# A change to a kernel

A Trainium2 kernel in Tile for eight cores. Each change is traced through the code before it is run; then its result is given, and at the end why.

## The inputs

From the reference program:

~~~python
kernel_name = 'mk_flamingo_gated_d1_seqx_r4_c3582e'
~~~

The reference program's inputs, by name, type and shape, before any split over the cores:

~~~text
x: bfloat16 [16, 256, 512]
ctx_1024: bfloat16 [16, 256, 256]
fside_BxSx2_0: bfloat16 [16, 256, 2]
g_xattn: bfloat16 [1]
g_ffn: bfloat16 [1]
L0_xattn_Wq: bfloat16 [512, 512]
L0_xattn_Wkv: bfloat16 [256, 1024]
L0_xattn_Wout: bfloat16 [512, 512]
L0_xattn_bout: bfloat16 [512]
L0_ffn_gate_w: bfloat16 [512, 8]
L0_ffn_up_w: bfloat16 [512, 2048]
L0_ffn_down_w: bfloat16 [2048, 512]
L0_ffn_expert_weight: bfloat16 [512, 512]
L0_ffn_ln_gamma: bfloat16 [512]
L0_ffn_ln_beta: bfloat16 [512]
~~~

## The kernel

This version passes the check below.

~~~python
import numpy as np
import ml_dtypes
import concourse.bass as bass
from concourse import mybir
from contextlib import ExitStack
BF = mybir.dt.bfloat16
F32 = mybir.dt.float32
ACT = mybir.ActivationFunctionType
OP = mybir.AluOpType
ENG = mybir.EngineType
NB = 2
NTOK = 256
EPS = 1e-5
def input_shard_spec():
    m = ("core_a", "core_b", "hbm")
    return {
        "x": (m, None, None),
        "ctx_1024": (m, None, None),
        "fside_BxSx2_0": (m, None, None),
    }
def _consts():
    cols = {}
    parts = []
    n = 0
    def put(name, a):
        nonlocal n
        a = np.asarray(a, np.float32)
        full = np.zeros((128, a.shape[1]), np.float32)
        full[: a.shape[0]] = a
        cols[name] = (n, n + a.shape[1])
        parts.append(full)
        n += a.shape[1]
    d = np.arange(128)
    put("ident", np.eye(128))
    freq = 10000.0 ** (-np.arange(4) / 4.0)
    f = np.zeros((2, 128))
    for i in range(128):
        r = i % 16
        f[r // 8, i] = freq[(r % 8) // 2] / (2 * np.pi) * (-1.0 if r % 2 == 0 else 1.0)
    rows = []
    rest = f.copy()
    for _ in range(3):
        h = rest.astype(ml_dtypes.bfloat16).astype(np.float64)
        rows.append(h)
        rest = rest - h
    fs = np.concatenate(rows + [np.zeros((2, 128))], 0)
    fc = fs.copy()
    fc[6, :] = 0.25
    put("fsin", fs)
    put("fcos", fc)
    even = ((d // 16) % 2 == 0).astype(np.float32)
    put("mask", np.stack([even, 1 - even], 1))
    return np.concatenate(parts, 1).astype(ml_dtypes.bfloat16), cols
def kernel(tc, ins, outs):
    nc = tc.nc
    out = outs[0]
    cdata, cc_ = _consts()
    cdram = nc.inline_tensor(cdata, name="consts_d")
    NCOL = cdata.shape[1]
    groups = [list(range(8))]
    with ExitStack() as st:
        P1 = st.enter_context(tc.tile_pool(name="one", bufs=1))
        PW = st.enter_context(tc.tile_pool(name="work", bufs=2))
        PP = st.enter_context(tc.tile_pool(name="probs", bufs=4))
        PS_L = st.enter_context(tc.tile_pool(name="psl", bufs=2, space=bass.MemoryType.PSUM))
        PS_M = st.enter_context(tc.tile_pool(name="psm", bufs=3, space=bass.MemoryType.PSUM))
        PS_1 = st.enter_context(tc.tile_pool(name="ps1", bufs=1, space=bass.MemoryType.PSUM))
        cst = P1.tile([128, NCOL], BF, name="cst")
        x = [P1.tile([128, 2, 512], BF, name=f"x{b}") for b in range(NB)]
        cx = [P1.tile([128, 2, 256], BF, name=f"cx{b}") for b in range(NB)]
        pos = P1.tile([128, NB, 2, 2], BF, name="pos")
        wq = P1.tile([128, 4, 512], BF, name="wq")
        wk = P1.tile([128, 2, 512], BF, name="wk")
        wv = P1.tile([128, 2, 512], BF, name="wv")
        wo = P1.tile([128, 4, 512], BF, name="wo")
        we = P1.tile([128, 4, 512], BF, name="we")
        wg = P1.tile([128, 4, 8], BF, name="wg")
        wu = [P1.tile([128, 4, 1024], BF, name=f"wu{i}") for i in range(2)]
        wd = [P1.tile([128, 8, 512], BF, name=f"wd{i}") for i in range(2)]
        gx = P1.tile([128, 1], BF, name="gx")
        gf = P1.tile([128, 1], BF, name="gf")
        bo = P1.tile([128, 512], BF, name="bo")
        gam = P1.tile([128, 512], BF, name="gam")
        bet = P1.tile([128, 512], BF, name="bet")
        def bc(ap):
            return ap.unsqueeze(0).to_broadcast([128] + list(ap.shape))
        def rows(ap):
            return ap.rearrange("(k p) n -> p k n", p=128)
        ld = nc.sync.dma_start
        kvv = rows(ins["L0_xattn_Wkv"])
        ld(out=cx[0][:], in_=rows(ins["ctx_1024"][0]))
        ld(out=x[0][:], in_=rows(ins["x"][0]))
        nc.scalar.dma_start(out=pos[:], in_=ins["fside_BxSx2_0"].rearrange("b (t p) d -> p b t d", p=128))
        nc.scalar.dma_start(out=cst[:], in_=cdram[:, :])
        ld(out=wk[:], in_=kvv[:, :, 0:512])
        ld(out=wq[:], in_=rows(ins["L0_xattn_Wq"]))
        ld(out=wv[:], in_=kvv[:, :, 512:1024])
        ld(out=cx[1][:], in_=rows(ins["ctx_1024"][1]))
        ld(out=x[1][:], in_=rows(ins["x"][1]))
        ld(out=gx[:], in_=bc(ins["g_xattn"][:]))
        ld(out=bo[:], in_=bc(ins["L0_xattn_bout"][:]))
        ld(out=wo[:], in_=rows(ins["L0_xattn_Wout"]))
        ld(out=wg[:], in_=rows(ins["L0_ffn_gate_w"]))
        ld(out=we[:], in_=rows(ins["L0_ffn_expert_weight"]))
        upv = rows(ins["L0_ffn_up_w"])
        dnv = rows(ins["L0_ffn_down_w"])
        for i in range(2):
            ld(out=wu[i][:], in_=upv[:, :, i * 1024:(i + 1) * 1024])
        ld(out=gf[:], in_=bc(ins["g_ffn"][:]))
        ld(out=gam[:], in_=bc(ins["L0_ffn_ln_gamma"][:]))
        ld(out=bet[:], in_=bc(ins["L0_ffn_ln_beta"][:]))
        for i in range(2):
            ld(out=wd[i][:], in_=dnv[:, 8 * i:8 * i + 8])
        def C(name):
            a, b = cc_[name]
            return cst[:, a:b]
        ident = C("ident")
        maskf = P1.tile([128, 2], F32, name="maskf")
        mhalf = P1.tile([128, 8], F32, name="mhalf")
        nc.gpsimd.memset(mhalf[:], -0.5)
        pos8 = P1.tile([128, NB, 2, 8], BF, name="pos8")
        nc.gpsimd.memset(pos8[:], 1.0)
        Va = P1.tile([128, NB, 2, 32, 17], BF, name="Va")
        nc.gpsimd.memset(Va[:, :, :, :, 16:17], 1.0)
        wqs = P1.tile([128, 4, 512], BF, name="wqs")
        wks = P1.tile([128, 2, 512], BF, name="wks")
        sint = P1.tile([128, NB, NTOK], BF, name="sint")
        cost = P1.tile([128, NB, NTOK], BF, name="cost")
        posT = P1.tile([8, NB * NTOK], BF, name="posT")
        MAGIC = 12582912.0
        xnT = P1.tile([128, NB, 4, NTOK], BF, name="xnT")
        cT = P1.tile([128, NB, 2, NTOK], BF, name="cT")
        QT = P1.tile([128, NB, 4, NTOK], BF, name="QT")
        KM = P1.tile([128, NB, 4, 2, NTOK], BF, name="KM")
        aT = P1.tile([128, NB, 4, NTOK], BF, name="aT")
        x2 = P1.tile([128, NB, 2, 512], F32, name="x2")
        xnT2 = P1.tile([128, NB, 4, NTOK], BF, name="xnT2")
        ysend = P1.tile([128, NB, 2, 512], BF, name="ysend")
        hT = P1.tile([128, 16, NTOK], BF, name="hT")
        recv = [[P1.tile([128, 8, 512], BF, name=f"recv{b}{t}") for t in range(2)] for b in range(NB)]
        tgx = P1.tile([128, 1], F32, name="tgx")
        tgf = P1.tile([128, 1], F32, name="tgf")
        gamt = P1.tile([128, 512], BF, name="gamt")
        bett = P1.tile([128, 512], F32, name="bett")
        bot = P1.tile([128, 512], F32, name="bot")
        vcopy = nc.vector.tensor_copy
        def acopy(o, i):
            nc.scalar.activation(o, i, ACT.Copy)
        def mmtile(shape, dt, name):
            return PS_M.tile(shape, dt, name=name, tag="mm")
        def swap(dst, src):
            for c in range(2):
                nc.gpsimd.tensor_copy(dst.rearrange("p k (i c) -> p k i c", c=2)[:, :, :, c],
                                      src.rearrange("p k (i c) -> p k i c", c=2)[:, :, :, 1 - c])
        def tables():
            for i in range(3):
                vcopy(pos8[:, :, :, 2 * i:2 * i + 2], pos[:])
            pp = mmtile([8, NB, 2, 128], BF, "pp")
            for b in range(NB):
                for t in range(2):
                    nc.tensor.transpose(pp[:, b, t, :], pos8[:, b, t, :], ident)
            vcopy(posT[:], pp[:].rearrange("p b t c -> p (b t c)"))
            for fn, tab in (("fcos", cost), ("fsin", sint)):
                tp = mmtile([128, NB * NTOK], F32, "tp")
                nc.tensor.matmul(tp[:], C(fn)[0:8, :], posT[:], start=True, stop=True)
                rn = PW.tile([128, NB * NTOK], F32, name="rn", tag="fw")
                nc.vector.tensor_scalar(rn[:], tp[:], MAGIC, MAGIC, OP.add, OP.subtract)
                rr = PW.tile([128, NB * NTOK], F32, name="rr", tag="fy")
                nc.vector.tensor_tensor(rr[:], tp[:], rn[:], OP.subtract)
                nc.scalar.activation(tab[:].rearrange("p b n -> p (b n)"), rr[:], ACT.Sin, scale=6.2831845)
        def layernorm_stats(src, nt, tag):
            st_ = PW.tile([128, nt, 6], F32, name="st", tag=tag + "st")
            mv = PW.tile([128, nt, 2], F32, name="mv", tag=tag + "mv")
            for t in range(nt):
                nc.vector.bn_stats(st_[:, t, :], src(t))
                nc.vector.bn_aggr(mv[:, t, :], st_[:, t, :])
            ve = PW.tile([128, nt], F32, name="ve", tag=tag + "ve")
            rs = PW.tile([128, nt], F32, name="rs", tag=tag + "rs")
            nc.gpsimd.tensor_scalar(ve[:], mv[:, :, 1], EPS, None, OP.add)
            nc.gpsimd.tensor_tensor(rs[:], ve[:], mhalf[:, 0:nt], OP.pow)
            return mv, rs
        def transposes(dst, src, n, cp):
            tp_ = mmtile([128, n, 128], BF, "tp_")
            for k in range(n):
                nc.tensor.transpose(tp_[:, k, :], src[:, k * 128:(k + 1) * 128], ident)
            cp(dst, tp_[:])
        def ctx_front(b):
            tp_ = mmtile([128, 2, NTOK], BF, "tpc")
            for t in range(2):
                for k in range(2):
                    nc.tensor.transpose(tp_[:, k, t * 128:(t + 1) * 128], cx[b][:, t, k * 128:(k + 1) * 128], ident)
            acopy(cT[:, b], tp_[:])
        fr = {}
        def x_stats(b):
            mv, rs = layernorm_stats(lambda t: x[b][:, t, :], 2, "l1")
            fr[b] = []
            for t in range(2):
                xn = PW.tile([128, 512], BF, name="xn")
                nc.vector.tensor_scalar(xn[:], x[b][:, t, :], mv[:, t, 0:1], rs[:, t:t + 1], OP.subtract, OP.mult)
                fr[b].append(xn)
        def x_front(b, t):
            transposes(xnT[:, b, :, t * 128:(t + 1) * 128], fr[b][t], 4, vcopy)
        def rope(wa, wb, nk, rhs, b, t):
            pr = mmtile([128, 2, NTOK], F32, "pr")
            for w_, o in ((wa, 0), (wb, 1)):
                for k in range(nk):
                    nc.tensor.matmul(pr[:, o, :], w_[:, k, t * 128:(t + 1) * 128], rhs[:, b, k, :],
                                     start=(k == 0), stop=(k == nk - 1))
            t1 = PW.tile([128, NTOK], BF, name="t1")
            t2 = PW.tile([128, NTOK], BF, name="t2")
            nc.vector.tensor_tensor(t1[:], pr[:, 0, :], cost[:, b, :], OP.mult)
            nc.vector.tensor_tensor(t2[:], pr[:, 1, :], sint[:, b, :], OP.mult)
            return t1, t2
        def k_proj(b, t):
            t1, t2 = rope(wk, wks, 2, cT, b, t)
            kk = PW.tile([128, NTOK], BF, name="kk")
            nc.vector.tensor_tensor(kk[:], t1[:], t2[:], OP.add)
            for e in range(2):
                nc.vector.tensor_scalar(KM[:, b, t, e, :], kk[:], maskf[:, e:e + 1], None, OP.mult)
        def q_proj(b, t):
            t1, t2 = rope(wq, wqs, 4, xnT, b, t)
            nc.vector.tensor_tensor(QT[:, b, t, :], t1[:], t2[:], OP.add)
        def v_proj(b, kt):
            pv = mmtile([128, 512], F32, "pv")
            for k in range(2):
                nc.tensor.matmul(pv[:], cT[:, b, k, kt * 128:(kt + 1) * 128], wv[:, k, :], start=(k == 0), stop=(k == 1))
            acopy(Va[:, b, kt, :, 0:16], pv[:].rearrange("p (h c) -> p h c", c=16))
        U_ps = {}
        an_ = {}
        def scores(b, t, e):
            lg = [PS_L.tile([128, 2, 2, NTOK], F32, name="lg", tag="lg") for _ in range(2)]
            for kt in range(2):
                for j in range(4):
                    r = slice(32 * j, 32 * j + 32)
                    nc.tensor.matmul(lg[j // 2][:, j % 2, kt, :], KM[r, b, t, e, kt * 128:(kt + 1) * 128], QT[r, b, t, :],
                                     start=True, stop=True, tile_position=(32 * j, 0))
            prs = []
            for jp in range(2):
                pr = PP.tile([128, 2, 2, NTOK], BF, name="pr_", tag="P")
                nc.scalar.activation(pr[:], lg[jp][:], ACT.Exp, scale=0.25)
                prs.append(pr)
            return prs
        def weigh(b, t, e, prs):
            if e == 0:
                U_ps[b, t] = PS_1.tile([128, 2, 8, 17], F32, name="U", tag="U")
            U = U_ps[b, t]
            for j in range(4):
                hh = 2 * j + e
                for qt in range(2):
                    for kt in range(2):
                        nc.tensor.matmul(U[:, qt, hh, :], prs[j // 2][:, j % 2, kt, qt * 128:(qt + 1) * 128],
                                         Va[:, b, kt, 8 * t + hh, :], start=(kt == 0), stop=(kt == 1),
                                         skip_group_check=True)
            if e == 1:
                R = PW.tile([128, 2, 8], F32, name="R")
                nc.vector.reciprocal(R[:], U[:, :, :, 16])
                an = PW.tile([128, 2, 8, 16], BF, name="an")
                nc.vector.tensor_tensor(an[:], U[:, :, :, 0:16], R[:].unsqueeze(3).to_broadcast([128, 2, 8, 16]), OP.mult)
                an_[b, t] = an
        def attn_T(b, t):
            tp_ = mmtile([128, NTOK], BF, "tpa")
            for qt in range(2):
                nc.tensor.transpose(tp_[:, qt * 128:(qt + 1) * 128], an_[b, t][:, qt].rearrange("p h c -> p (h c)"), ident)
            vcopy(aT[:, b, t, :], tp_[:])
        def prep(b):
            for t in range(2):
                nc.gpsimd.tensor_tensor(x2[:, b, t, :], x[b][:, t, :], bot[:], OP.add)
        def out_proj(b, t):
            po = mmtile([128, 512], F32, "po")
            for k in range(4):
                nc.tensor.matmul(po[:], aT[:, b, k, t * 128:(t + 1) * 128], wo[:, k, :], start=(k == 0), stop=(k == 3))
            nc.vector.scalar_tensor_tensor(x2[:, b, t, :], po[:], tgx[:, 0:1], x2[:, b, t, :], OP.mult, OP.add)
            mv, rs = layernorm_stats(lambda _: x2[:, b, t, :], 1, "l2")
            xn = PW.tile([128, 512], BF, name="xn2")
            nc.vector.tensor_scalar(xn[:], x2[:, b, t, :], mv[:, 0, 0:1], rs[:, 0:1], OP.subtract, OP.mult)
            fr[b, t] = xn
        def mid(b, t):
            transposes(xnT2[:, b, :, t * 128:(t + 1) * 128], fr[b, t], 4, vcopy)
            nc.gpsimd.tensor_tensor(x2[:, b, t, :], x2[:, b, t, :], bett[:], OP.add)
        Es = {}
        def expert(b, t):
            tk = slice(t * 128, (t + 1) * 128)
            pg = mmtile([128, 8], F32, "pg")
            for k in range(4):
                nc.tensor.matmul(pg[:], xnT2[:, b, k, tk], wg[:, k, :], start=(k == 0), stop=(k == 3))
            m8 = PW.tile([128, 8], F32, name="m8")
            nc.vector.max(m8[:], pg[:])
            s2 = PW.tile([128, 1], F32, name="s2")
            nc.vector.tensor_tensor(s2[:], m8[:, 0:1], m8[:, 1:2], OP.add)
            pe = mmtile([128, 512], F32, "pe")
            for k in range(4):
                nc.tensor.matmul(pe[:], xnT2[:, b, k, tk], we[:, k, :], start=(k == 0), stop=(k == 3))
            es = PW.tile([128, 512], F32, name="es", tag="fw")
            nc.scalar.activation(es[:], pe[:], ACT.Copy, scale=s2[:, 0:1])
            Es[b, t] = es
        def up(b, m2):
            ph = mmtile([128, 2, NTOK], F32, "ph")
            for mm in range(2):
                m = 2 * m2 + mm
                for k in range(4):
                    nc.tensor.matmul(ph[:, mm, :], wu[m // 8][:, k, (m % 8) * 128:(m % 8 + 1) * 128], xnT2[:, b, k, :],
                                     start=(k == 0), stop=(k == 3))
            r = PW.tile([128, 2, NTOK], BF, name="r")
            if b == 0:
                nc.vector.tensor_scalar(r[:], ph[:], 0.0, None, OP.max)
                nc.gpsimd.tensor_tensor(hT[:, 2 * m2:2 * m2 + 2, :], r[:], r[:], OP.mult)
            else:
                nc.scalar.activation(r[:], ph[:], ACT.Relu)
                nc.vector.tensor_tensor(hT[:, 2 * m2:2 * m2 + 2, :], r[:], r[:], OP.mult)
        pd_ = {}
        def down(b, t, part):
            if part == 0:
                pd_[b, t] = mmtile([128, 512], F32, "pd")
            pd = pd_[b, t]
            for k in range(8 * part, 8 * part + 8):
                nc.tensor.matmul(pd[:], hT[:, k, t * 128:(t + 1) * 128], wd[k // 8][:, k % 8, :],
                                 start=(k == 0), stop=(k == 15))
            if part == 0:
                return
            y = PW.tile([128, 512], F32, name="y", tag="fy")
            nc.vector.tensor_tensor(y[:], pd[:], Es[b, t][:], OP.add)
            mv, rs = layernorm_stats(lambda _: y[:], 1, "l3")
            yn = PW.tile([128, 512], BF, name="yn")
            nc.vector.tensor_scalar(yn[:], y[:], mv[:, 0, 0:1], rs[:, 0:1], OP.subtract, OP.mult)
            y2 = PW.tile([128, 512], BF, name="y2")
            nc.vector.tensor_tensor(y2[:], yn[:], gamt[:], OP.mult)
            nc.vector.tensor_tensor(ysend[:, b, t, :], y2[:], x2[:, b, t, :], OP.add)
        def send(b, t):
            rv = recv[b][t]
            with tc.collective(replica_groups=groups, shared_outs=[rv[:]], sems=1) as cc:
                (rs_,) = cc.sems
                inc = cc.remote_dma_broadcast_einops(rv[:], ysend[:, b, t, :], remote_sem=rs_, repeat="R p f -> S p R f")
                cc.wait_inc(rs_, inc, acquire=[rv[:]])
            ov = out.rearrange("(r b) (t p) d -> b t p r d", b=NB, p=128)
            nc.sync.dma_start(out=ov[b, t], in_=rv[:])
        with tc.manual_schedule(engines={ENG.PE}):
            swap(wks[:], wk[:])
            swap(wqs[:], wq[:])
            vcopy(maskf[:], C("mask"))
            tables()
            ctx_front(0)
            x_stats(0)
            k_proj(0, 0)
            x_front(0, 0)
            x_front(0, 1)
            q_proj(0, 0)
            nc.scalar.activation(tgx[:], gx[:], ACT.Tanh)
            nc.scalar.activation(tgf[:], gf[:], ACT.Tanh)
            nc.gpsimd.tensor_scalar(bot[:], bo[:], tgx[:, 0:1], None, OP.mult)
            prep(0)
            nc.gpsimd.tensor_scalar(gamt[:], gam[:], tgf[:, 0:1], None, OP.mult)
            nc.gpsimd.tensor_scalar(bett[:], bet[:], tgf[:, 0:1], None, OP.mult)
            prep(1)
            def attention(b, fill):
                prev = None
                for s in range(8):
                    t, e = s // 2, s % 2
                    prs = scores(b, t, e)
                    if prev is not None:
                        weigh(b, *prev)
                    for f in fill[s]:
                        f()
                    if prev is not None and prev[1] == 1:
                        attn_T(b, prev[0])
                    prev = (t, e, prs)
                weigh(b, *prev)
            L = lambda f, *a: (lambda: f(*a))
            fill0 = [
                [L(v_proj, 0, 0), L(v_proj, 0, 1), L(k_proj, 0, 1)],
                [L(q_proj, 0, 1), L(ctx_front, 1)],
                [L(k_proj, 0, 2), L(x_stats, 1), L(q_proj, 0, 2)],
                [L(k_proj, 0, 3), L(q_proj, 0, 3)],
                [L(x_front, 1, 0), L(x_front, 1, 1), L(k_proj, 1, 0)],
                [L(q_proj, 1, 0), L(v_proj, 1, 0), L(v_proj, 1, 1)],
                [L(k_proj, 1, 1), L(q_proj, 1, 1)],
                [L(k_proj, 1, 2), L(q_proj, 1, 2)],
            ]
            attention(0, fill0)
            fill1 = [
                [L(attn_T, 0, 3), L(k_proj, 1, 3), L(q_proj, 1, 3)],
                [L(out_proj, 0, 0), L(out_proj, 0, 1)],
                [L(mid, 0, 0), L(mid, 0, 1), L(up, 0, 0)],
                [L(up, 0, 1), L(up, 0, 2)],
                [L(up, 0, 3), L(up, 0, 4)],
                [L(up, 0, 5), L(up, 0, 6)],
                [L(up, 0, 7), L(expert, 0, 0)],
                [L(expert, 0, 1), L(down, 0, 0, 0)],
            ]
            attention(1, fill1)
            attn_T(1, 3)
            down(0, 0, 1)
            send(0, 0)
            out_proj(1, 0)
            out_proj(1, 1)
            down(0, 1, 0)
            down(0, 1, 1)
            send(0, 1)
            mid(1, 0)
            mid(1, 1)
            for m2 in range(8):
                up(1, m2)
            expert(1, 0)
            expert(1, 1)
            down(1, 0, 0)
            down(1, 0, 1)
            send(1, 0)
            down(1, 1, 0)
            down(1, 1, 1)
            send(1, 1)
~~~

## The check

Each version is built for the chip and then run in the instruction-level simulator with its race detector on. The run must end, and the outputs must be finite and agree with the reference within bounds. A version can fail by a data race, a semaphore race, a deadlock, NaN or inf, wrong values, a read of memory that it has not written, or a refusal by the build. The simulator fills memory that was never written with NaN and refuses most reads of bytes that still belong to an earlier tile. Tile gives a tile its slot at its first write; tiles of one tag take their slots in the order in which the code first writes them, while other ready work may be reordered; a deadlock over slots is found when the kernel is built. The race detector takes semaphore waits and drains, with what follows from them, as order. Queue order serves between TensorE's matmuls and transposes, except in the row-tile case below; on another engine it does not order a compute instruction's write after an earlier compute instruction's read, whatever the distance. It also counts as data races, when nothing orders them, two engines on one PSUM bank and 32-partition quadrant, reads included; two matmuls from different row tiles of one tiling mode into one bank and quadrant; and two Pool instructions in which different Q7 cores both read or both write the same 16 partitions, the cores being counted from each operand's start partition. A wait on an engine's compute instruction covers its earlier compute instructions. Most reads of SBUF or PSUM bytes last written under another tensor's name are refused, padding included.

## Change 1, to the kernel above

~~~diff
--- before.py
+++ after.py
@@ -225,6 +225,65 @@
             for k in range(2):
                 nc.tensor.matmul(pv[:], cT[:, b, k, kt * 128:(kt + 1) * 128], wv[:, k, :], start=(k == 0), stop=(k == 1))
             acopy(Va[:, b, kt, :, 0:16], pv[:].rearrange("p (h c) -> p h c", c=16))
+        Rall = P1.tile([128, NB, 4, 2, 8], F32, name="Rall")
+        ones1 = P1.tile([128, 1], BF, name="ones1")
+        nc.gpsimd.memset(ones1[:], 1.0)
+        LO, HI = 2.0 ** -64, 2.0 ** 64
+        def guard_flag(b):
+            Rb = Rall[:, b].rearrange("p t q h -> p (t q h)")
+            c = PW.tile([128, 64], F32, name="gc")
+            nc.vector.tensor_scalar(c[:], Rb, LO, HI, OP.max, OP.min)
+            bad = PW.tile([128, 64], BF, name="gbad")
+            bs = PW.tile([128, 1], F32, name="gbs")
+            nc.vector.scalar_tensor_tensor(bad[:], c[:], 1.0, Rb, OP.mult, OP.not_equal, accum_out=bs[:])
+            bb = PW.tile([128, 1], BF, name="gbb")
+            vcopy(bb[:], bs[:])
+            pf = mmtile([1, 1], F32, "pf")
+            nc.tensor.matmul(pf[:], bb[:], ones1[:], start=True, stop=True)
+            fl = PW.tile([1, 1], mybir.dt.int32, name="gfl")
+            vcopy(fl[:], pf[:])
+            return fl
+        def guard(b, fl):
+            rv = nc.values_load(fl[0:1, 0:1], engines=(ENG.PE, ENG.Activation, ENG.DVE, ENG.Pool, ENG.SP), min_val=0, max_val=8192)
+            with tc.If(rv > 0):
+                with tc.For_i(0, 4, 1) as t:
+                    qf = PW.tile([128, NTOK], BF, name="qf", tag="qf")
+                    vcopy(qf[:], QT[:, b, bass.ds(t, 1), :].rearrange("p o n -> p (o n)"))
+                    kf = PW.tile([128, 2, NTOK], BF, name="kf", tag="kf")
+                    vcopy(kf[:], KM[:, b, bass.ds(t, 1), :, :].rearrange("p o e n -> p (o e) n"))
+                    vf = PW.tile([128, 2, 8, 17], BF, name="vf", tag="vf")
+                    vcopy(vf[:], Va[:, b, :, bass.ds(t * 8, 8), :])
+                    for qt in range(2):
+                        qs = slice(qt * 128, qt * 128 + 128)
+                        U = PS_1.tile([128, 8, 17], F32, name="Uf", tag="U")
+                        for hh in range(8):
+                            j, e = hh // 2, hh % 2
+                            r = slice(32 * j, 32 * j + 32)
+                            ps = mmtile([128, NTOK], F32, "fs")
+                            nc.tensor.matmul(ps[:], qf[r, qs], kf[r, e, :],
+                                             start=True, stop=True, tile_position=(32 * j, 0))
+                            mx = PW.tile([128, 1], F32, name="fmx")
+                            nc.vector.tensor_reduce(mx[:], ps[:], mybir.AxisListType.X, OP.max)
+                            nm = PW.tile([128, 1], F32, name="fnm")
+                            nc.vector.tensor_scalar(nm[:], mx[:], -0.25, None, OP.mult)
+                            pr = PW.tile([128, NTOK], BF, name="fpr", tag="fpr")
+                            nc.scalar.activation(pr[:], ps[:], ACT.Exp, bias=nm[:], scale=0.25)
+                            pt = mmtile([128, 2, 128], BF, "fpt")
+                            for kt in range(2):
+                                nc.tensor.transpose(pt[:, kt, :], pr[:, kt * 128:kt * 128 + 128], ident)
+                            ptc = PW.tile([128, 2, 128], BF, name="fptc", tag="fptc")
+                            vcopy(ptc[:], pt[:])
+                            for kt in range(2):
+                                nc.tensor.matmul(U[:, hh, :], ptc[:, kt, :],
+                                                 vf[:, kt, hh, :],
+                                                 start=(kt == 0), stop=(kt == 1), skip_group_check=True)
+                        R = PW.tile([128, 8], F32, name="fR")
+                        nc.vector.reciprocal(R[:], U[:, :, 16])
+                        an = PW.tile([128, 8, 16], BF, name="fan")
+                        nc.vector.tensor_tensor(an[:], U[:, :, 0:16], R[:].unsqueeze(2).to_broadcast([128, 8, 16]), OP.mult)
+                        tp_ = mmtile([128, 128], BF, "ftp")
+                        nc.tensor.transpose(tp_[:], an[:].rearrange("p h c -> p (h c)"), ident)
+                        vcopy(aT[:, b, bass.ds(t, 1), qs].rearrange('p o n -> p (o n)'), tp_[:])
         U_ps = {}
         an_ = {}
         def scores(b, t, e):
@@ -252,10 +311,10 @@
                                          Va[:, b, kt, 8 * t + hh, :], start=(kt == 0), stop=(kt == 1),
                                          skip_group_check=True)
             if e == 1:
-                R = PW.tile([128, 2, 8], F32, name="R")
-                nc.vector.reciprocal(R[:], U[:, :, :, 16])
+                R = Rall[:, b, t]
+                nc.vector.reciprocal(R, U[:, :, :, 16])
                 an = PW.tile([128, 2, 8, 16], BF, name="an")
-                nc.vector.tensor_tensor(an[:], U[:, :, :, 0:16], R[:].unsqueeze(3).to_broadcast([128, 2, 8, 16]), OP.mult)
+                nc.vector.tensor_tensor(an[:], U[:, :, :, 0:16], R.unsqueeze(3).to_broadcast([128, 2, 8, 16]), OP.mult)
                 an_[b, t] = an
         def attn_T(b, t):
             tp_ = mmtile([128, NTOK], BF, "tpa")
@@ -376,9 +435,10 @@
                 [L(k_proj, 1, 2), L(q_proj, 1, 2)],
             ]
             attention(0, fill0)
+            FL = []
             fill1 = [
-                [L(attn_T, 0, 3), L(k_proj, 1, 3), L(q_proj, 1, 3)],
-                [L(out_proj, 0, 0), L(out_proj, 0, 1)],
+                [L(attn_T, 0, 3), L(k_proj, 1, 3), L(q_proj, 1, 3), lambda: FL.append(guard_flag(0))],
+                [lambda: guard(0, FL[0]), L(out_proj, 0, 0), L(out_proj, 0, 1)],
                 [L(mid, 0, 0), L(mid, 0, 1), L(up, 0, 0)],
                 [L(up, 0, 1), L(up, 0, 2)],
                 [L(up, 0, 3), L(up, 0, 4)],
@@ -388,6 +448,8 @@
             ]
             attention(1, fill1)
             attn_T(1, 3)
+            FL.append(guard_flag(1))
+            guard(1, FL[1])
             down(0, 0, 1)
             send(0, 0)
             out_proj(1, 0)
~~~

### Trace

1. The hunks, in order.
- Hunk 1 adds `Rall` (512 bytes per partition) and `ones1` with its memset.
- Hunk 1 also adds `guard_flag`, which uses small PW tiles and one PSUM tile `pf` under tag `mm`.
- Hunk 1 also adds `guard`: a `values_load` on five engines, `tc.If`, and a `For_i` of 4 trips. It has PW tiles, `fs`, `fpt` and `ftp` under tag `mm`, and `Uf` under tag `U` of PS_1.
- Hunk 2 makes `R` a slice of `Rall` in `weigh`.
- Hunk 3 puts `guard_flag(0)` at the end of `fill1[0]` and `guard(0, FL[0])` first in `fill1[1]`.
- Hunk 4 puts `guard_flag(1)` and `guard(1, FL[1])` between `attn_T(1, 3)` and `down(0, 0, 1)`.

2. Is every byte of `Rall[:, 0]` written before `guard_flag(0)` reads it? `attention(0, fill0)` runs s = 0..7, and the `e == 1` calls of `weigh` come for t = 0, 1, 2 at s = 2, 4, 6. The call for t = 3 is the trailing `weigh(b, *prev)`. Each writes `Rall[:, b, t]`, a [128, 2, 8] block, through `nc.vector.reciprocal(R, U[:, :, :, 16])`. Four blocks of 16 make the 64 columns read as `"p t q h -> p (t q h)"`. All four precede `attention(1, ...)`, so the read is covered. For b = 1 the last block is written at the end of `attention(1)`, before `guard_flag(1)`.

3. The operands of the flag. `c` clamps R between 2^-64 and 2^64 with `OP.max, OP.min`. The `scalar_tensor_tensor` compares `c*1.0` with R and puts the count in fp32 `bs`. Both tensor inputs start at partition 0, so the different-quadrant hang of the Trainium skill's Vector engine page does not arise. A count of at most 64 per partition is exact in bf16. The matmul `pf` contracts 128 partitions of `bb` and `ones1` into [1, 1] fp32 PSUM, and DVE reads it into int32 SBUF. `ones1` is memset beforehand. These operands are within the engine rules.

4. The operands inside `guard`. `QT[:, b, bass.ds(t, 1), :]` gives [128, 1, 256], and flattening makes the [128, 256] of `qf`. `KM[...]` gives [128, 1, 2, 256], flattened to [128, 2, 256]. `Va[:, b, :, bass.ds(t * 8, 8), :]` gives [128, 2, 8, 17], matching `vf`. For the last trip, t = 3, heads 24..31 lie within 32. Score matmuls take partitions 32j..32j+31 with `tile_position=(32 * j, 0)`, which matches the start partition. `fs` is 1 KiB, `fpt` 512 bytes and `Uf` 544 bytes, each within a bank.

5. Space. PSUM holds two `lg` slots of 4 KiB (4 banks), three `mm` banks and one `U` bank, which is all 8. The new tiles add no tag, so the total does not grow. In SBUF the P1 tiles sum to about 158 KB, PP is 8 KB, and PW was roughly 22 KB. The additions (`kf` 2 KB, `vf`, `qf`, `fpr`, `fptc` about 1 KB each, and smaller ones) are near 9 KB. The sum, near 198 KB, stays well below the usable 208 KiB (about 213 KB).

6. Tag `mm` at the second guard. `down(0, 0, 0)` in `fill1[7]` wrote `pd_[0, 0]`, whose reader comes in `down(0, 0, 1)` after `guard(1)`. One of three `mm` slots is thus held. `guard_flag(1)` uses one slot for `pf`, read by the copy to `fl`, then free. In the loop `fs` and `fpt` each have their readers before the next need. Two slots suffice for that chain, provided that slots come from a free pool, so no cycle is seen here on the printed lines.

7. Tag `U` at the first guard: is the single slot free there? The pool is `PS_1 = ... bufs=1`. Running `attention(1, fill1)`:
- s = 0: t = 0, e = 0. `scores(1, 0, 0)`; `prev` is None, so no `weigh`. `fill1[0]` runs, ending in `guard_flag(0)`. `prev` becomes (0, 0, prs).
- s = 1: `scores(1, 0, 1)`; then `weigh(1, 0, 0, prs)`. With `e == 0`, `U_ps[b, t] = PS_1.tile(..., tag="U")` and 16 matmuls write its even heads, so this tile takes the only slot. Then `fill1[1]` runs, whose first entry is `guard(0, FL[0])`.
- s = 2: `scores(1, 1, 0)`, then `weigh(1, 0, 1, prs)`, which writes the odd heads of that same `U_ps[1, 0]` and reads it by `reciprocal` and `tensor_tensor`.
So at `guard(0)` the tile `U_ps[1, 0]` is half filled, and its last accessors lie at s = 2.

8. What does `guard(0)` then ask for? At t-loop entry, qt = 0, `U = PS_1.tile([128, 8, 17], F32, name="Uf", tag="U")`. Its first write is the matmul into `U[:, 0, :]`, with hh = 0 and kt = 0. That write needs the one slot of tag `U`. The slot is released only after all accessors of `U_ps[1, 0]`, which include the PE matmuls of `weigh(1, 0, 1)` and the DVE reads that depend on them.

9. Could the scheduler run those accessors before the guard? PE is under `tc.manual_schedule(engines={ENG.PE})`, and the guard's matmuls are coded before `weigh(1, 0, 1)`. Tiles of one tag are also first written in code order, which puts `Uf` after `U_ps[1, 0]` and before `U_ps[1, 1]`. The `If` is scheduled as a discrete unit, so instructions outside it cannot be interleaved with those inside. The matmul into `Uf` waits for the release, and the release waits for matmuls behind the whole `If`. That is a closed cycle.

10. Does it matter that `rv > 0` is false on ordinary data? Slots are assigned when the kernel is built, and the body is traced whatever the flag holds. The cycle is met at the build, not only when the branch is taken.

11. The same question at `guard(1)`. It follows the trailing `weigh(1, 3, 1)`, whose reads finish `U_ps[1, 3]`, and nothing later uses the tag. The slot is free there, so only the first guard is stuck.

12. Neighbouring order for `aT`: `attn_T(0, 3)` in `fill1[0]` precedes the guard, and `out_proj(0, 0)` follows it, so the dataflow order is as intended. How the builder treats a dynamic loop inside a manual schedule is not decided by the printed lines.

13. Weighing. The certain fault is the single `U` slot held by the half-accumulated `U_ps[1, 0]` while `Uf` wants it inside the `If` at s = 1. A builder refusal of some operand while the code is traced could come earlier, but no line shows one. The forecast is a slot deadlock found at the build.

Verdict before the run: it deadlocks (chance of passing: 4 in 100).

### Result

The version deadlocked.

~~~text
concourse.bass_interp.DeadlockException: Deadlock detected!
Tile Uf_883 (needed by I-864, BassTileConditionalBlock from kernel.py::248) is waiting for a slot of tag 'U' of pool 'ps1' (bufs=1); all of that tag's slots are held by U_833.
If the tiles on a line above must be live at the same time, raise bufs= for their tag or give some of them another tag.
Core 0, ins I-1140, InstMatmult from kernel.py::330 deadlocked waiting for instruction I-1010, InstTensorCopy from kernel.py::286 to complete in instruction I-1140
Core 0, ins I-1140, InstMatmult from kernel.py::330 deadlocked waiting for instruction I-864, BassTileConditionalBlock from kernel.py::248 to start in instruction I-1140
Core 0, ins I-1140, InstMatmult from kernel.py::330 deadlocked waiting for instruction I-1137, InstMatmult from kernel.py::285 to start in instruction I-1140
Core 0, ins I-1141, InstMatmult from kernel.py::330 deadlocked waiting for instruction I-1010, InstTensorCopy from kernel.py::286 to complete in instruction I-1141
Core 0, ins I-1141, InstMatmult from kernel.py::330 deadlocked waiting for instruction I-1140, InstMatmult from kernel.py::330 to start in instruction I-1141
Core 0, ins I-1141, InstMatmult from kernel.py::330 deadlocked waiting for instruction I-1137, InstMatmult from kernel.py::285 to start in instruction I-1141
Core 0, ins I-1142, InstMatmult from kernel.py::330 deadlocked waiting for instruction
~~~

## Trying a fix

Steps 7 to 9 found this: U_833 is `U_ps[1, 0]`, Uf_883 waits inside conditional I-864, and I-1140 is an `out_proj` matmul behind it. `guard(0, FL[0])` can run before `weigh(1, 0, 0)`, at the end of `fill1[0]`; another tag would need a ninth bank.

~~~diff
--- before.py
+++ after.py
@@ -438,6 +438,6 @@
             FL = []
             fill1 = [
-                [L(attn_T, 0, 3), L(k_proj, 1, 3), L(q_proj, 1, 3), lambda: FL.append(guard_flag(0))],
-                [lambda: guard(0, FL[0]), L(out_proj, 0, 0), L(out_proj, 0, 1)],
+                [L(attn_T, 0, 3), L(k_proj, 1, 3), L(q_proj, 1, 3), lambda: FL.append(guard_flag(0)), lambda: guard(0, FL[0])],
+                [L(out_proj, 0, 0), L(out_proj, 0, 1)],
                 [L(mid, 0, 0), L(mid, 0, 1), L(up, 0, 0)],
                 [L(up, 0, 1), L(up, 0, 2)],
~~~

At s = 0 no `weigh` of batch 1 has been traced, and `U_ps[0, 3]` has had its last reads, so `Uf` can take the slot and return it before `U_ps[1, 0]`. `attn_T(0, 3)` still precedes the guard and `out_proj` follows it. No space is added. At `guard(1)` only `pd_[0, 0]` holds a `mm` slot, leaving two. The remaining risk is a second fault in the dynamic loop or flag load that the deadlock hid. Chance of passing: 77 in 100.

The patched version deadlocked.

~~~text
concourse.bass_interp.DeadlockException: Deadlock detected!
Tile fs_1594 (needed by I-1574, BassTileConditionalBlock from kernel.py::248) is waiting for a slot of tag 'mm' of pool 'psm' (bufs=3); only 1 of that tag's slots is held (by pd_1517), but this control-flow block can't start until as many are free as its body uses.
If the tiles on a line above must be live at the same time, raise bufs= for their tag or give some of them another tag.
Core 0, ins I-1849, InstMatmult from kernel.py::375 deadlocked waiting for instruction I-1574, BassTileConditionalBlock from kernel.py::248 to start in instruction I-1849
Core 0, ins I-1850, InstMatmult from kernel.py::375 deadlocked waiting for instruction I-1849, InstMatmult from kernel.py::375 to start in instruction I-1850
[cut]
~~~

### A second try, on top of the first

The first fault is gone: the message no longer names tag `U`. A second one, which it hid, now shows, at the other guard. The holder pd_1517 is `pd_[0, 0]`, written by `down(0, 0, 0)` in `fill1[7]` and read only in `down(0, 0, 1)`, after `guard(1, FL[1])`. Conditional I-1574 cannot start until as many `mm` slots are free as its body uses; `fs`, `fpt` and `ftp` share that tag, so likely all three, and two are free. I-1849, at the matmul of `down`, waits for the block; the listing is cut there. Inserting `guard(1, FL[1])` between the two halves of `down(0, 0)` set this off. The guard must follow the last `weigh(1, 3, 1)`, so the first half of the product has to move behind it. PSUM has no bank for a fourth slot.

~~~diff
--- before.py
+++ after.py
@@ -445,5 +445,5 @@
                 [L(up, 0, 5), L(up, 0, 6)],
                 [L(up, 0, 7), L(expert, 0, 0)],
-                [L(expert, 0, 1), L(down, 0, 0, 0)],
+                [L(expert, 0, 1)],
             ]
             attention(1, fill1)
@@ -451,4 +451,5 @@
             FL.append(guard_flag(1))
             guard(1, FL[1])
+            down(0, 0, 0)
             down(0, 0, 1)
             send(0, 0)
~~~

At `guard(1)` every earlier `mm` tile, `pf` and the one of `attn_T(1, 3)` included, then has its last reader ahead of the block, so three slots come free, and `U` is free too. The body's other tags belong to the guard alone. `hT` keeps the values of batch 0 until `up(1, m2)`, so both halves of `down` still read them. No space is added. Left is a fault in executing the dynamic loop or flag load. Chance of passing: 84 in 100.

The patched version passed the check.

The run confirms that both slot deadlocks are gone; it does not show the branch taken, and the patched version was not run on a chip. The patch cures both. It gives up `scores(1, 0, 1)` ahead of the first guard and `down(0, 0, 0)` as filler in `attention(1, fill1)`. The first try's "another tag would need a ninth bank" holds only for a new tag: the existing tag `mm` takes no new bank. The second try's "has to move behind it" is too strong: `down(0, 0, 1)`, which reads nothing that `guard(1, FL[1])` writes, could instead move ahead of the guard, which also puts the last read of `pd_[0, 0]` before the block.

## Why change 1 failed

The deciding rules are the check's slot rule with `bufs=1` for tag `U`, and the `If` as one unit with PE in code order under `manual_schedule`. In the passing kernel the same half-filled `U` spans the fills safely, because no fill uses tag `U`.

The second fault has its own rule, given by the message of the first try: a control-flow block cannot start until as many slots of a tag are free as its body uses. It is not enough that the tiles in the body could take turns in fewer slots. The body of `guard` uses more than the two `mm` slots left beside `pd_[0, 0]`, and with `bufs=3` that means all three. In the passing kernel `pd` could stay open from `fill1[7]` to `down(0, 0, 1)`, because no block stood between them and `attn_T(1, 3)`, the only other user of tag `mm` there, needs just one of the two free slots.

On a chip. The build stops while the instructions are being ordered, so no program exists and nothing reaches a chip.

The trace in hindsight. The forecast of a slot deadlock was right, and steps 7 to 9 decided it: the half-filled tile, the single slot and the `If` as one unit. The message refines step 8, since it attaches the need for `Uf` to the whole block. The result bears out step 10: the body counts whatever the flag holds.

Step 6's conclusion is refuted by the first try. It held that two free `mm` slots suffice for the chain in the loop, but this block has to find all the `mm` slots its body uses free before it starts. Step 11 is right about tag `U`, yet its closing "only the first guard is stuck" fails for the same reason: the second guard was stuck on tag `mm`.

Step 12 leaves the dynamic loop open. The patched version was built with it and passed; nothing printed shows that the branch was taken.

To carry over. When a block under `tc.If` is inserted between the first write and the last read of a tile that its body does not use, check its tag: the block starts only when as many slots of that tag are free as its body uses, so the slot held across it by that tile does not count, even where the body's tiles could take turns, above all with PE in manual order.
